# A change to a kernel

A Trainium2 kernel in raw Bass. Each change is traced through the code before it is run; then its result is given, and at the end why.

## The inputs

From the reference program:

~~~python
kernel_name = 'mk_gnn_preln_d4_gnn_r32_5c0426'
~~~

The reference program's inputs, by name, type and shape:

~~~text
x: float32 [3125, 128]
src: int32 [100000]
dst: int32 [100000]
L0_gnn_W: float32 [128, 128]
L0_gnn_b: float32 [128]
L1_gnn_Ws: float32 [3, 128, 128]
L1_gnn_Wd: float32 [3, 128, 128]
L1_gnn_att_s: float32 [3, 4, 32]
L1_gnn_att_d: float32 [3, 4, 32]
L1_gnn_b: float32 [3, 128]
L2_gnn_M_w: float32 [128, 256]
L2_gnn_M_b: float32 [128]
L2_gnn_U_w: float32 [128, 1664]
L2_gnn_U_b: float32 [128]
L2_gnn_bn_gamma: float32 [128]
L2_gnn_bn_beta: float32 [128]
L3_gnn_W1_neigh: float32 [128, 128]
L3_gnn_W1_root: float32 [128, 128]
L3_gnn_b1: float32 [128]
L3_gnn_W2_neigh: float32 [128, 128]
L3_gnn_W2_root: float32 [128, 128]
L3_gnn_b2: float32 [128]
~~~

## The kernel

This version passes the check below. Parts that the changes do not touch are left out, as marked.

~~~python
from contextlib import ExitStack
import concourse.bass as bass
from concourse import mybir
ALU = mybir.AluOpType
ACT = mybir.ActivationFunctionType
F32 = mybir.dt.float32
BF16 = mybir.dt.bfloat16
F16 = mybir.dt.float16
I32 = mybir.dt.int32
P = 128
D = 128
H = 4
C = D // H
HC = C + 1
GATW = H * HC
BIG = 1.5e38
NEG_SLOPE, GAT_EPS = 0.2, 1e-16
LN_EPS, BN_EPS, STD_EPS, PNA_DELTA = 1e-5, 1e-5, 1e-30, 2.5
GAT, PNA = "gat", "pna"
KINDS = [GAT, GAT, GAT, PNA]
SLOTS = 4
BT = 5
HOT_S = 9
GAT_LOGITS = 2
PAIR_ROWS = 5
HALVES = [range(0, 13), range(13, 25)]
HOT_A = 5
BANKS = 7
ROWS_SLOTS = 2
G, W = 512, 16
GJ = G // P
HOTS = 4
CONVS = 4
STATES = 6
DENSE_T = 32
class Pass:
    def __init__(self, number, kind, lane, before):
        self.number, self.kind = number, kind
        self.steps = 7 if kind == PNA else 14
        self.by_pe = {GAT: 2, PNA: 0}[kind]
# ... lines 41 to 60 left out
    def gathered(self, rnd, s):
        n = self.dma_steps(s) * 16
        return self.gathers0[s] + n + rnd * n
    def dma_steps(self, s):
        return self.by_dma - s % 2
    def updated(self, rnd, s):
        n = self.group_updates
        return rnd * (SLOTS * n) + (self.steps0 + (s + 1) * n)
def build(nc, x, src, dst, W0, b0, Ws, Wd, att_s, att_d, gat_b, M_w, M_b, U_w, U_b, gamma, beta,
          W1n, W1r, b1, W2n, W2r, b2, out):
    N, E = x.shape[0], src.shape[0]
    NT = 25
    NN = P * NT
    NB = NT // BT
    TAIL = N - (NT - 1) * P
    MID = N // 2
    LANE = 784
    EP = P * LANE
    LAST_LANE = E - (P - 1) * LANE
# ... lines 80 to 82 left out
    CP = nC // 2
    nS = nC + nT - 1
    STEPS = -(-nS // STATES) * STATES
    QW = NT * W
    DUMP = nT + 4
    LAST_PAIR = E - (CP - 1) * 2 * G
    LATE = 96
# ... lines 90 to 92 left out
    NBK = len(blocks)
    TPB = DENSE_T * W // P
    def tiles(b):
        return range(TPB * b, min(TPB * b + TPB, NT))
# ... lines 97 to 99 left out
    TW = max(p.table_w for p in passes)
    GMAX = max(NT * (2 * TW + D), max(SLOTS * p.steps * p.step_w for p in passes))
    RMAX = max(ROWS_SLOTS * p.steps * p.state_w for p in passes)
    with ExitStack() as ctx:
        def sb(name, shape, dt=F32):
            return ctx.enter_context(nc.sbuf_tensor(name, shape, dt))
        def ps(name, shape):
            return ctx.enter_context(nc.psum_tensor(name, shape, F32))
        def sem(name):
            return ctx.enter_context(nc.semaphore(name))
        table_d = {w: nc.dram_tensor(f"table{w}", (NN, w), F32).ap() for w in {p.table_w for p in passes}}
        rows_d = {w: nc.dram_tensor(f"rows{w}", (EP, w), F32).ap() for w in {p.state_w for p in passes}}
        start_ad_d = nc.dram_tensor("start_ad", (EP + NN, H), F32).ap()
        pe_src_d = nc.dram_tensor("pe_src_d", (LANE // 14 * 2 * P,), F16).ap()
        odd_src_d = nc.dram_tensor("odd_src_d", (LANE // 28 * P,), F16).ap()
        edge_d = nc.dram_tensor("edge_d", (nC, 3 * G), F16).ap()
        A_d = nc.dram_tensor("A_d", (DUMP + STEPS, P, QW), F32).ap()
        SIDE = GMAX + RMAX
        SIDE_W = max(LANE * H, NT * (GATW + H))
        TAB = SIDE + SIDE_W
        TAB_W = NT * 3 * TW // 2
        ROOT = TAB + TAB_W
        ABUF = DENSE_T * QW
        U = 2 * ABUF
        MB = U + NT * D
        BIGW = max(ROOT + NT * D, MB + 2 * DENSE_T * W)
        big = sb("big", [P, BIGW])
# ... lines 127 to 138 left out
        before = sb("before", [P, P])
# ... lines 140 to 177 left out
        Z = sb("Z", [P, 4 * D])
# ... lines 179 to 183 left out
        psT = [ps(f"psT{i}", [P, 512]) for i in range(2)]
# ... lines 185 to 187 left out
        psH = ps("psH", [P, 512])
        psS = ps("psS", [P, 512])
# ... lines 190 to 202 left out
        h1 = pick[:].rearrange("p (t d) -> p t d", d=D)
        def words(at, n):
            return big[:, at:at + n]
        src_g = words(0, 2 * G).bitcast(I32)
# ... lines 207 to 211 left out
        q_t = words(23 * G, 2 * G).bitcast(F16).rearrange("p (k e) -> p k e", k=4)
# ... lines 213 to 218 left out
        iota_q = words(32 * G, QW // 2).bitcast(F16)
# ... lines 220 to 225 left out
        hot_q = words(0, HOTS * GJ * QW // 2).bitcast(BF16).rearrange("p (z j q) -> p z j q", z=HOTS, j=GJ)
        hot_l = words(8 * G, HOTS * GJ * P // 2).bitcast(BF16).rearrange("p (z j q) -> p z j q", z=HOTS, j=GJ)
        state_a = words(10 * G, STATES * QW).rearrange("p (z q) -> p z q", z=STATES)
        assert HOTS * GJ * QW // 2 <= 8 * G and 10 * G + STATES * QW <= 17 * G
        qT = words(TAB, 4 * G).rearrange("p (j t) -> p j t", j=GJ)
        loT = words(TAB + 4 * G, 4 * G).bitcast(BF16).rearrange("p (j t c) -> p j t c", j=GJ, c=2)
        assert TAB + 8 * G <= U
        dist = words(MB, 2 * QW).bitcast(BF16).rearrange("p (z q) -> p z q", z=4)
        w_raw = pick[:, 0:16 * D].rearrange("p (k d) -> p k d", d=D)
        w_d = pick[:, 16 * D:19 * D].rearrange("p (l d) -> p l d", d=D)
        att_sb = pick[:, 19 * D:25 * D].rearrange("p (a l d) -> p a l d", l=3, d=D)
        dlast = lane_e
        PS = LANE // 14 * 2
        PO = LANE // 28
# ... lines 240 to 244 left out
        PW = PAIR_ROWS * P
        GAP = GMAX + ROWS_SLOTS * passes[0].steps * passes[0].state_w
# ... lines 247 to 258 left out
        def gathered_rows(p, s):
            n = p.steps * p.step_w
            return ring[:, s * n:(s + 1) * n].rearrange("p (k w) -> p k w", w=p.step_w)
        def state_rows(p, r):
            n = p.steps * p.state_w
            return ring[:, GMAX + r * n:GMAX + (r + 1) * n].rearrange("p (k w) -> p k w", w=p.state_w)
        def ytab(p):
            return ring[:, 0:NT * p.table_w].rearrange("p (t w) -> p t w", w=p.table_w)
# ... lines 267 to 270 left out
        def ends(p):
            at = GMAX if p.kind == GAT else 0
            return ring[:, at:at + NT * p.state_w].rearrange("p (t w) -> p t w", w=p.state_w)
        assert NT * (GATW + H) <= RMAX
        def pick_t(t):
            return pick[:, P * t:P * t + P]
# ... lines 277 to 284 left out
        const_rdy = sem("const_rdy")
# ... lines 286 to 288 left out
        dve_chain = sem("dve_chain")
        dl_rdy = sem("dl_rdy")
        lanes_rdy = sem("lanes_rdy")
        part_rdy, field_rdy, edge_rdy, edge_out = sem("part_rdy"), sem("field_rdy"), sem("edge_rdy"), sem("edge_out")
        marks_rdy, mark_ps, chunk_rdy, chunk_ps = sem("marks_rdy"), sem("mark_ps"), sem("chunk_rdy"), sem("chunk_ps")
        blk_rdy, c_rdy, edge_t_in = sem("blk_rdy"), sem("c_rdy"), sem("edge_t_in")
        q_rdy, qT_ps, loT_ps, qT_rdy, loT_rdy = sem("q_rdy"), sem("qT_ps"), sem("loT_ps"), sem("qT_rdy"), sem("loT_rdy")
        hot_v, hot_d, hot_s, hot_p = sem("hot_v"), sem("hot_d"), sem("hot_s"), sem("hot_p")
        conv_ps, state_rdy = sem("conv_ps"), sem("state_rdy")
        state_out = [sem(f"state_out{z}") for z in range(STATES)]
        a_in = [sem(f"a_in{z}") for z in range(2)]
        dense_ps, mb_rdy, red_rdy, deg_ps = sem("dense_ps"), sem("mb_rdy"), sem("red_rdy"), sem("deg_ps")
        deg_used, node_out_ps, node_out = sem("deg_used"), sem("node_out_ps"), sem("node_out")
        total_ps = sem("total_ps")
# ... lines 303 to 357 left out
        def dense_weights(m):
            if m == 0:
                return wT[:, 0, :], wT[:, 0, :]
            return w_sage[:, m - 1, 0:D], w_sage[:, m - 1, D:2 * D]
        block = ctx.enter_context(nc.Block())
        @block.sync
        def _(sp):
            def by_tiles(dram, t0, t1):
                return dram[t0 * P:t1 * P, :].rearrange("(t p) w -> p t w", p=P)
# ... lines 367 to 383 left out
                    sp.dma_start(to[p0:p1, :], frm[p0 * LANE:p1 * LANE].rearrange("(p j) -> p j", j=LANE)).then_inc(done, 16)
                sp.dma_start(to[P - 1:P, 0:LAST_LANE].rearrange("p (a j) -> p a j", a=16),
                             frm[(P - 1) * LANE:E].rearrange("(p a j) -> p a j", p=1, a=16)).then_inc(done, 16)
            sp.wait_ge(edge_rdy, 3)
            sp.dma_start(edge_d.rearrange("(p a) w -> p a w", a=2),
                         edge_s[0:CP, :, :, :].rearrange("p a f e -> p a (f e)")).then_inc(edge_out, 16)
            sp.wait_ge(side_cleared, 1)
            sp.dma_start(start_ad_d[0:EP, :].rearrange("(p j) h -> p (j h)", p=P),
                         side[:, 0:LANE * H]).then_inc(zero_in, 16)
            sp.wait_ge(blk_rdy, 1)
            with sp.Fori(0, STEPS // STATES, 1) as rnd:
                for z in range(STATES):
                    sp.wait_ge(state_rdy, rnd * STATES + (z + 1))
                    to = sp.value_load(blk[0:1, bass.ds(rnd * STATES + z, 1)], min_val=0, max_val=DUMP + STEPS - 1)
                    sp.dma_start(A_d[bass.ds(to, 1), :, :].rearrange("b p q -> p (b q)"),
                                 state_a[:, z, :]).then_inc(state_out[z], 16)
            for z in range(STATES):
                sp.wait_ge(state_out[z], 16 * (STEPS // STATES))
            def load_counts(m, b):
                a, n = blocks[b]
                at = NBK * m + b
                z = (at + 1) % 2
                if at >= 2:
                    sp.wait_ge(dense_ps, at - 1)
                if m == 0 and b >= 2:
                    sp.wait_ge(red_rdy, b - 1)
                sp.dma_start(abuf[z][:, 0:n, :], A_d[a:a + n, :, :].rearrange("b p q -> p b q")).then_inc(a_in[z], 16)
# ... lines 411 to 426 left out
                def broadcast_pair(rnd, z):
                    sp.dma_start(src_bc[:, z, 0:P], pe_src_d[bass.ds(rnd * (4 * P * (SLOTS // 2) // 2) + (2 * z + 1) * P, P)
                                                             ].partition_broadcast(P)).then_inc(src_bc_in[z], 16)
# ... lines 430 to 434 left out
                def store(rnd, final=False):
                    for s in range(SLOTS):
                        sp.wait_ge(updated, p.updated(rnd, s))
                        sp.dma_start(lanes[:, bass.ds(rnd * (SLOTS * p.steps) + s * p.steps, p.steps), :],
                                     state_rows(p, s % ROWS_SLOTS)).then_inc(rows_out[s % ROWS_SLOTS], 16)
                        if p.pairs and s % 2 and not final:
                            broadcast_pair(rnd + 1, s // 2)
# ... lines 442 to 458 left out
            sp.wait_ge(zero_in, 16)
            sp.wait_ge(table_out, 16 * NB * len(passes))
            for r in range(ROWS_SLOTS):
                sp.wait_ge(rows_out[r], passes[-1].rows0 + passes[-1].groups // ROWS_SLOTS * 16)
        @block.gpsimd
        def _(pool):
# ... lines 465 to 468 left out
            pool.affine_select(out=ident[:], in_=ident[:], compare_op=ALU.not_equal, fill=1.0, base=0,
                               pattern=[[-1, P]], channel_multiplier=1).then_inc(const_rdy, 1)
            pool.affine_select(out=before[:], in_=before[:], compare_op=ALU.is_ge, fill=1.0, base=0,
                               pattern=[[-1, P]], channel_multiplier=1).then_inc(const_rdy, 1)
            pool.iota(iota_t, [[1, G]], base=0, channel_multiplier=0,
                      allow_small_or_imprecise_dtypes=True).then_inc(const_rdy, 1)
            pool.iota(chunk_id[:], [[1, 2]], base=0, channel_multiplier=2,
                      allow_small_or_imprecise_dtypes=True).then_inc(const_rdy, 1)
            pool.iota(step_id[:], [[P, 4]], base=0, channel_multiplier=1,
                      allow_small_or_imprecise_dtypes=True).then_inc(const_rdy, 1)
            pool.iota(lane_last[:], [[LANE, 2]], base=LANE, channel_multiplier=LANE,
                      allow_small_or_imprecise_dtypes=True).then_inc(const_rdy, 1)
            pool.iota(node_id[:], [[P, NT]], base=0, channel_multiplier=1,
                      allow_small_or_imprecise_dtypes=True).then_inc(const_rdy, 1)
            pool.iota(iota_q, [[1, QW]], base=1, channel_multiplier=0,
                      allow_small_or_imprecise_dtypes=True).then_inc(const_rdy, 1)
            pool.iota(iota_l, [[1, P]], base=0, channel_multiplier=0,
                      allow_small_or_imprecise_dtypes=True).then_inc(const_rdy, 1)
            pool.wait_ge(c_rdy, 1)
            pool.wait_ge(edge_out, 16)
            for k in range(4):
                pool.indirect_dma_start(out=edge_t[:, k, :, :].rearrange("p f e -> p (f e)"), out_offset=None, in_=edge_d,
                                        in_offset=bass.IndirectOffsetOnAxis(ap=c_i[:, k:k + 1], axis=0)
                                        ).then_inc(edge_t_in, 16)
            pool.wait_ge(qT_rdy, 4)
            for t in range(0, STEPS, 2):
                if t >= HOTS:
                    pool.wait_ge(conv_ps, t - HOTS + 1)
                pool.tensor_scalar(hot_q[:, t % HOTS, GJ - 2, :], iota_q, qT[:, GJ - 2, t:t + 1], None,
                                   ALU.is_equal).then_inc(hot_p, 1)
            for p in passes:
                g = p.number
                if p.kind == GAT:
                    if g:
                        pool.wait_ge(ad_in, 16 * g)
                    else:
                        pool.wait_ge(zero_in, 16)
                        pool.wait_ge(index_rdy, 2)
                    for t in range(NT):
                        pool.wait_ge(y_rdy, 2 * NT * p.number + 2 * (t + 1))
                        pool.indirect_dma_start(out=start_ad_d, out_offset=bass.IndirectOffsetOnAxis(
                            ap=start_i[:, t:t + 1], axis=0), in_=ytab(p)[:, t, GATW + H:GATW + 2 * H],
                            in_offset=None).then_inc(ad_scattered, 16)
                pool.wait_ge(table_out, 16 * NB * (p.number + 1))
                table = table_d[p.table_w]
# ... lines 514 to 546 left out
        def _(act):
            def deviations(n):
                for b in range(NB):
                    at = slice(BT * b, BT * (b + 1))
                    act.wait_ge(var_rdy, NB * n + b + 1)
                    nc.scalar.activation(rstd[:, at], mv[:, at, 1], ACT.Sqrt, bias=eps[:, 0:1]).then_inc(std_rdy, 1)
            def normalize(n):
                for b in range(NB):
                    act.wait_ge(norm_rdy, NB * n + b + 1)
                    for t in range(BT * b, BT * (b + 1)):
                        ins = nc.scalar.activation(u[:, t, :], xt[:, t, :], ACT.Relu, bias=shift[:, t:t + 1],
                                                   scale=rstd[:, t:t + 1])
                    ins.then_inc(u_rdy, 1)
            def keep_batch(stage, b):
                k = min(4, NT - 4 * b)
                act.wait_ge(hT_ps, 7 * stage + b + 1)
                nc.scalar.activation(hT[:, 4 * b:4 * b + k, :],
                                     psT[b % 2][:, 0:k * P].rearrange("f (t n) -> f t n", n=P),
                                     ACT.Relu).then_inc(hT_rdy, 1)
            def keep_hT(stage):
                for b in range(7):
                    keep_batch(stage, b)
            def largest(g, b):
                at = slice(BT * b, BT * (b + 1))
                act.wait_ge(ga_in, NB * g + b + 1)
                nc.scalar.activation(sm[:, 1, at, :], sm[:, 1, at, :], ACT.Exp).then_inc(ga_rdy, 1)
            def sums_out(m, b):
                at = NBK * m + b
                n = blocks[b][1] * W
                act.wait_ge(dense_ps, at + 1)
                if at >= 2:
                    act.wait_ge(node_out_ps, NT * ((at - 2) // NBK) + tiles((at - 2) % NBK)[-1] + 1)
                nc.scalar.copy(mb[at % 2][:, 0:n], psT[at % 2][:, 0:n]).then_inc(mb_rdy, 1)
            for to, frm in loads:
                act.dma_start(to, frm).then_inc(w_in, 16)
            act.wait_ge(part_rdy, 1)
            nc.scalar.copy(edge_s[:, :, 0, :], part_i[0].rearrange("p (a e) -> p a e", a=2)).then_inc(edge_rdy, 1)
            act.wait_ge(part_rdy, 2)
            nc.scalar.copy(edge_s[:, :, 2, :], part_i[3].rearrange("p (a e) -> p a e", a=2)).then_inc(edge_rdy, 1)
            deviations(0)
            normalize(0)
            for k in range(4):
                act.wait_ge(loT_ps, k + 1)
                nc.scalar.copy(loT[:, :, k * P:(k + 1) * P, :],
                               psT[1][:].rearrange("p (j t) -> p j t", j=GJ).unsqueeze(3).broadcast_to([P, GJ, P, 2])
                               ).then_inc(loT_rdy, 1)
            act.wait_ge(qT_rdy, 4)
            for t in range(STEPS + 1):
                if t < STEPS:
                    if t >= 4:
                        act.wait_ge(hot_s, t - 3)
                    nc.scalar.activation(dist[:, t % 4, :], iota_q, ACT.Square, bias=qT[:, GJ - 1, t:t + 1],
                                         scale=-1.0).then_inc(hot_d, 1)
                if t >= 1:
                    v = t - 1
                    act.wait_ge(hot_d, v + 1)
                    if v >= HOTS:
                        act.wait_ge(conv_ps, v - HOTS + 1)
                    nc.scalar.activation(hot_q[:, v % HOTS, GJ - 1, :], dist[:, v % 4, :], ACT.Relu, bias=1.0,
                                         scale=-1.0).then_inc(hot_s, 1)
            keep_hT(0)
            for b in range(NBK):
                sums_out(0, b)
            act.wait_ge(deg_rdy, 1)
            nc.scalar.activation(amp[:], deg[:], ACT.Ln, bias=1.0).then_inc(ln_rdy, 1)
            deviations(1)
            act.wait_ge(dense_ps, NBK)
# ... lines 614 to 617 left out
                def rows_of(b):
                    for t in range(4 * b, min(4 * b + 4, NT)):
                        act.wait_ge(y_ps, NT * p.number + t + 1)
                        y, pt = ytab(p), psY[t % 2]
                        nc.scalar.copy(y[:, t, 0:GATW].rearrange("p (h c) -> p h c", h=H)[:, :, 0:C],
                                       pt[:, 0:D].rearrange("p (h c) -> p h c", h=H)).then_inc(y_rdy, 1)
                        nc.scalar.copy(y[:, t, GATW:GATW + 2 * H], pt[:, D:D + 2 * H]).then_inc(y_rdy, 1)
                def high(b):
                    act.wait_ge(y_rdy, 2 * NT * p.number + 10 * (b + 1))
                    nc.scalar.copy(table_s[:, 5 * b:5 * b + 5, 0, 0:w], ytab(p)[:, 5 * b:5 * b + 5, :]).then_inc(hi_rdy, 1)
                def middle(b):
                    act.wait_ge(rest_rdy, p.splits0 + b + 1)
                    nc.scalar.copy(table_s[:, 5 * b:5 * b + 5, 1, 0:w], rest[:, 5 * b:5 * b + 5, 0:w]).then_inc(mid_rdy, 1)
# ... lines 631 to 649 left out
                def window(rnd, s):
                    at = bass.ds(rnd * (SLOTS * p.steps) + s * p.steps, p.steps)
                    z = s % SLOTS
                    nc.scalar.copy(src_win[:, z, 0:p.steps], src_i[:, at]).then_inc(src_rdy, 1)
                    if p.kind == GAT:
                        nc.scalar.copy(links[:, z, :, 1:15], keep[:, 1, at].unsqueeze(1).broadcast_to([P, H, p.steps]))
                    nc.scalar.copy(keep_win[:, z, :, 0:p.steps], keep[:, :, at]).then_inc(keep_rdy, 1)
                def broadcast(q):
                    to, z = src_bc[:, q % 2, :], q % 2
                    act.dma_start(to[:, 0:4 * P], pe_src_d[4 * P * q:4 * P * (q + 1)].partition_broadcast(P)
                                  ).then_inc(src_bc_in[z], 16)
                    act.dma_start(to[:, 4 * P:5 * P], odd_src_d[P * q:P * (q + 1)].partition_broadcast(P)
                                  ).then_inc(src_bc_in[z], 16)
                def own_hots(q, h):
                    act.wait_ge(src_bc_in[q % 2], p.src_bc0 + q // 2 * 32 + 32)
                    if q:
                        act.wait_ge(fetched, p.halves0 + 2 * (q - 1) + h + 1)
                    for t in tiles_a[h]:
                        ins = nc.scalar.activation(hot_of[t], src_bc[:, q % 2, :], ACT.Square,
                                                   bias=node_c[:, t:t + 1], scale=-1.0)
                    ins.then_inc(distant, 1)
                    act.wait_ge(distant, p.halves0 + 2 * q + h + 1)
                    at = hot_a[:, HOT_A * h:HOT_A * (h + 1), :]
                    nc.scalar.activation(at, at, ACT.Relu, bias=1.0, scale=-1.0).then_inc(is_src_rdy, 1)
                def pair_hots(q):
                    act.wait_ge(src_bc_in[q % 2], p.src_bc0 + q // 2 * 16 + 16)
                    if q:
                        act.wait_ge(fetched, p.halves0 + q)
                    for t in range(HOT_S):
                        ins = nc.scalar.activation(is_src[:, t, P:2 * P], src_bc[:, q % 2, 0:P], ACT.Square,
                                                   bias=node_c[:, t:t + 1], scale=-1.0)
                    ins.then_inc(distant, 1)
                    act.wait_ge(distant, p.halves0 + q + 1)
                    nc.scalar.activation(is_src[:, 0:HOT_S, 0:P], is_src[:, 0:HOT_S, P:2 * P], ACT.Relu,
                                         bias=1.0, scale=-1.0).then_inc(is_src_rdy, 1)
# ... lines 685 to 789 left out
        def _(pe):
            def to_features_batch(stage, b):
                if b >= 2:
                    pe.wait_ge(hT_rdy, 7 * stage + b - 1)
                pe.wait_ge(u_rdy, NB * stage + min(4 * b + 3, NT - 1) // BT + 1)
                for t in range(4 * b, min(4 * b + 4, NT)):
                    ins = nc.tensor.transpose(psT[b % 2][:, (t % 4) * P:(t % 4 + 1) * P], u[:, t, :], ident[:])
                ins.then_inc(hT_ps, 1)
            def to_features(stage):
                for b in range(7):
                    to_features_batch(stage, b)
            def neighbour_sums(m, b, rows):
                at = NBK * m + b
                n = blocks[b][1]
                pe.wait_ge(a_in[(at + 1) % 2], 16 * (at // 2 + 1))
                if at >= 2:
                    pe.wait_ge(mb_rdy, at - 1)
                for s in range(NT):
                    ins = nc.tensor.matmul(psT[at % 2][:, 0:n * W].rearrange("f (b w) -> f b w", w=W), rows[:, s, :],
                                           abuf[(at + 1) % 2][:, 0:n, W * s:W * s + W], start=(s == 0), stop=(s == NT - 1))
                ins.then_inc(dense_ps, 1)
            def node_outputs(m, b):
                at = NBK * m + b
                neigh, own = dense_weights(m)
                pe.wait_ge(mb_rdy, at + 1)
                for t in tiles(b):
                    i = NT * m + t
                    if i >= 2:
                        pe.wait_ge(node_out, i - 1)
                    k = t - TPB * b
                    nc.tensor.matmul(psY[i % 2][:, 0:D], mb[at % 2][:, k * P:(k + 1) * P], neigh, start=True, stop=True)
                    nc.tensor.matmul(psY[i % 2][:, D:2 * D], hT[:, t, :], own, start=True, stop=True).then_inc(node_out_ps, 1)
            pe.wait_ge(const_rdy, 9)
            pe.wait_ge(marks_rdy, 1)
            for a in range(2):
                ins = nc.tensor.matmul(psH[:], ones[0:CP, :], marks[0:CP, a, :], start=(a == 0), stop=(a == 1))
            ins.then_inc(mark_ps, 1)
            pe.wait_ge(chunk_rdy, 1)
            for k in range(4):
                ins = nc.tensor.matmul(psS[:, k:k + 1], chunk1[:, k * P:(k + 1) * P], ident[:, 0:1], start=True, stop=True)
            ins.then_inc(chunk_ps, 1)
            pe.wait_ge(w_in, 16 * len(loads))
            for b in range(4):
                if b >= 2:
# ... lines 834 to 837 left out
            pe.wait_ge(wT_rdy, 4)
            pe.wait_ge(edge_t_in, 64)
            for k in range(4):
                pe.wait_ge(q_rdy, k + 1)
                if k:
                    pe.wait_ge(qT_rdy, k)
                for j in range(GJ):
                    ins = nc.tensor.matmul(psT[0][:, j * P:(j + 1) * P], q_t[:, k, j * P:(j + 1) * P], ident_h[:],
                                           start=True, stop=True)
                ins.then_inc(qT_ps, 1)
                if k:
                    pe.wait_ge(loT_rdy, k)
                for j in range(GJ):
                    ins = nc.tensor.matmul(psT[1][:, j * P:(j + 1) * P], edge_t[:, k, 2, j * P:(j + 1) * P], ident_h[:],
                                           start=True, stop=True)
                ins.then_inc(loT_ps, 1)
            for t in range(STEPS):
                pe.wait_ge(hot_v, t + 1)
                if t >= CONVS:
                    pe.wait_ge(state_rdy, t - CONVS + 1)
                for j in range(GJ):
                    if j == GJ - 2 and t % 2 == 0:
                        pe.wait_ge(hot_p, t // 2 + 1)
                    if j == GJ - 1:
                        pe.wait_ge(hot_s, t + 1)
                    ins = nc.tensor.matmul(psC[t % CONVS][:, 0:QW], hot_l[:, t % HOTS, j, :], hot_q[:, t % HOTS, j, :],
                                           start=(j == 0), stop=(j == GJ - 1))
                ins.then_inc(conv_ps, 1)
            pe.wait_ge(state_rdy, STEPS)
            to_features(0)
            pe.wait_ge(dl_rdy, 1)
            nc.tensor.transpose(psH[:, 0:P], dlast[:, 0, :], ident[:]).then_inc(dl_ps, 1)
            pe.wait_ge(pe_cols, 1)
            nc.tensor.transpose(psS[0:PS, 0:P], lane_x[:, 0, 0:PS], ident[:])
            nc.tensor.transpose(psS[0:PO, P:2 * P], lane_x[:, 1, 0:PO], ident[:]).then_inc(pe_src_ps, 1)
            pe.wait_ge(pe_src_rdy, 1)
            pe.wait_ge(hT_rdy, 7)
# ... lines 875 to 890 left out
            nc.tensor.matmul(psS[:, 64:64 + NT], before[:], deg[:], start=True, stop=True)
            nc.tensor.matmul(psS[:, 96:96 + NT], ones[:], deg[:], start=True, stop=True).then_inc(total_ps, 1)
            pe.wait_ge(pick_rdy, NBK)
            for t in range(NT):
# ... lines 895 to 974 left out
                    def node_sum(t):
                        n = P if t < NT - 1 else TAIL
                        pe.wait_ge(pna_rdy, t + 1)
                        return nc.tensor.matmul(psS[:, 0:D], ones[0:n, :], hbn[0:n, t, :], start=(t == 0), stop=(t == NT - 1))
# ... lines 979 to 1009 left out
            def back_to_features(b):
                bank = [psL, psZ][b % 2]
                if b >= 2:
                    pe.wait_ge(h1T_rdy, b - 1)
                pe.wait_ge(h1_rdy, tiles(b)[-1] + 1)
                for t in tiles(b):
                    k = t - TPB * b
                    ins = nc.tensor.transpose(bank[:, k * P:(k + 1) * P], h1[:, t, :], ident[:])
                ins.then_inc(h1T_ps, 1)
# ... lines 1019 to 1032 left out
        def _(dve):
            v = nc.vector
            chain = [0]
            def link(ins):
                chain[0] += 1
                ins.then_inc(dve_chain, 1)
                dve.wait_ge(dve_chain, chain[0])
            def over_heads(a, n):
                return a.unsqueeze(len(a.shape)).broadcast_to(list(a.shape) + [n])
            def over_feats(a):
                return a.unsqueeze(2).broadcast_to([P, a.shape[1], D])
            def over_tiles(a, n):
                return a.unsqueeze(1).broadcast_to([P, n, D])
            def moments(b):
                for t in range(BT * b, BT * (b + 1)):
                    ins = v.bn_stats(stats[:, t, :], xt[:, t, :])
                link(ins)
                for t in range(BT * b, BT * (b + 1)):
                    ins = v.bn_aggr(mv[:, t, :], stats[:, t, :])
                ins.then_inc(var_rdy, 1)
            def scales(norm):
                for b in range(NB):
                    at = slice(BT * b, BT * (b + 1))
                    dve.wait_ge(std_rdy, NB * norm + b + 1)
                    link(v.reciprocal(rstd[:, at], rstd[:, at]))
                    v.scalar_tensor_tensor(shift[:, at], mv[:, at, 0], -1.0, rstd[:, at],
                                           ALU.mult, ALU.mult).then_inc(norm_rdy, 1)
# ... lines 1060 to 1068 left out
            def fields():
                dve.wait_ge(dst_g_in, 48)
                v.tensor_single_scalar(part_i[0], dst_g, 4, op=ALU.arith_shift_right).then_inc(part_rdy, 1)
                v.tensor_single_scalar(part_i[1], dst_g, W - 1, op=ALU.bitwise_and).then_inc(field_rdy, 1)
                dve.wait_ge(src_g_in, 48)
                v.tensor_single_scalar(part_i[3], src_g, P - 1, op=ALU.bitwise_and).then_inc(part_rdy, 1)
                v.tensor_single_scalar(part_i[2], src_g, 7, op=ALU.arith_shift_right).then_inc(field_rdy, 1)
                dve.wait_ge(field_rdy, 1)
                v.tensor_scalar(dlow, part_i[1], 1.0, None, ALU.add).then_inc(field_rdy, 1)
                dve.wait_ge(field_rdy, 3)
                v.scalar_tensor_tensor(edge_s[:, :, 1, :], part_i[2].rearrange("p (a e) -> p a e", a=2), float(W),
                                       dlow.rearrange("p (a e) -> p a e", a=2), ALU.mult, ALU.add).then_inc(edge_rdy, 1)
            def path():
                dve.wait_ge(part_rdy, 1)
                dve.wait_ge(const_rdy, 9)
                link(v.tensor_copy(pos[:, 0:2], part_i[0].rearrange("p (a e) -> p a e", a=2)[:, :, 0]))
                link(v.tensor_scalar(pos[:, 2:4], chunk_id[:], 1.0, None, ALU.min))
                link(v.tensor_tensor(pos[:, 0:2], pos[:, 0:2], pos[:, 2:4], ALU.mult))
                link(v.tensor_tensor(pos[:, 0:2], pos[:, 0:2], chunk_id[:], ALU.add))
                for a in range(2):
                    ins = v.tensor_scalar(marks[:, a, :], iota_t, pos[:, a:a + 1], None, ALU.is_equal)
                ins.then_inc(marks_rdy, 1)
                v.tensor_copy(ident_h[:], ident[:])
                dve.wait_ge(mark_ps, 1)
                link(v.tensor_copy(mark, psH[:]))
                v.tensor_tensor_scan(chunk1, ones[:, 0:1].broadcast_to([P, G]), mark, 0.0, ALU.mult, ALU.add).then_inc(chunk_rdy, 1)
                dve.wait_ge(chunk_rdy, 1)
                link(v.scalar_tensor_tensor(blk_t[:, 0:STEPS], chunk1[:, 0:STEPS], float(DUMP - 1), mark[:, 1:STEPS + 1],
                                            ALU.add, ALU.mult))
                link(v.tensor_tensor(blk_t[:, 0:STEPS], blk_t[:, 0:STEPS], iota_t[:, 0:STEPS], ALU.add))
                link(v.scalar_tensor_tensor(blk_t[:, 0:STEPS], blk_t[:, 0:STEPS], 1.0, chunk1[:, 0:STEPS],
                                            ALU.add, ALU.subtract))
                dve.wait_ge(chunk_ps, 1)
                link(v.tensor_scalar(c_f, psS[:, 0:4], -1.0, None, ALU.add))
                v.tensor_copy(c_i, c_f).then_inc(c_rdy, 1)
                v.tensor_copy(blk[:, 0:STEPS], blk_t[:, 0:STEPS]).then_inc(blk_rdy, 1)
                link(v.tensor_tensor(T_c, step_id[:], c_f, ALU.subtract))
            def columns():
                dve.wait_ge(edge_t_in, 64)
                for k in range(4):
                    v.scalar_tensor_tensor(q_t[:, k, :], edge_t[:, k, 0, :], T_c[:, k:k + 1], edge_t[:, k, 1, :],
                                           ALU.is_equal, ALU.mult).then_inc(q_rdy, 1)
                for k in range(4):
                    dve.wait_ge(qT_ps, k + 1)
                    v.tensor_copy(qT[:, :, k * P:(k + 1) * P],
                                  psT[0][:].rearrange("p (j t) -> p j t", j=GJ)).then_inc(qT_rdy, 1)
            def counts():
                link(v.memset(state_a[:, STATES - 1, :], 0.0))
                def hots(t):
                    if t >= HOTS:
                        dve.wait_ge(conv_ps, t - HOTS + 1)
                    v.tensor_tensor(hot_l[:, t % HOTS, :, :].rearrange("p j (l c) -> p j l c", c=2),
                                    iota_l.rearrange("p (l c) -> p l c", c=2).unsqueeze(1).broadcast_to([P, GJ, P // 2, 2]),
                                    loT[:, :, t, :].unsqueeze(2).broadcast_to([P, GJ, P // 2, 2]), ALU.is_equal)
                    for j in range(GJ - 1 if t % 2 else GJ - 2):
                        ins = v.tensor_scalar(hot_q[:, t % HOTS, j, :], iota_q, qT[:, j, t:t + 1], None, ALU.is_equal)
                    ins.then_inc(hot_v, 1)
                dve.wait_ge(qT_rdy, 4)
                dve.wait_ge(loT_rdy, 4)
                hots(0)
                hots(1)
                for t in range(STEPS):
                    if t + 2 < STEPS:
                        hots(t + 2)
                    dve.wait_ge(conv_ps, t + 1)
                    if t:
                        dve.wait_ge(state_rdy, t)
                    if t >= STATES:
                        dve.wait_ge(state_out[t % STATES], 16 * (t // STATES))
                    v.scalar_tensor_tensor(state_a[:, t % STATES, :], state_a[:, (t - 1) % STATES, :], mark[:, t:t + 1],
                                           psC[t % CONVS][:, 0:QW], ALU.mult, ALU.add).then_inc(state_rdy, 1)
            def weights():
                for b in range(4):
                    dve.wait_ge(wT_ps, b + 1)
                    v.tensor_copy(wT[:, 4 * b:4 * b + 4, :],
                                  psT[b % 2][:].rearrange("p (k d) -> p k d", d=D)).then_inc(wT_rdy, 1)
                dve.wait_ge(w_in, 16 * len(loads))
                link(v.tensor_tensor(att_sb[:, 0, :, :], att_sb[:, 0, :, :], w_att[:, :, 0:D], ALU.mult))
                link(v.tensor_tensor(att_sb[:, 1, :, :], att_sb[:, 1, :, :], w_d, ALU.mult))
                for k in range(2):
                    for n in range(3):
                        link(v.reduce_sum(w_att[:, n, D + H * k:D + H * (k + 1)],
                                          att_sb[:, k, n, :].rearrange("p (h c) -> p h c", h=H), mybir.AxisListType.X))
            def lanes():
                dve.wait_ge(src_in, 64)
                link(v.tensor_scalar(node_c[:], node_id[:], -float(MID), None, ALU.add))
                v.tensor_scalar(lane_x[:, 0, 0:PS].rearrange("p (g k) -> p g k", k=2),
                                src_i[:].rearrange("p (g n) -> p g n", n=14)[:, :, 12:14], -float(MID), None, ALU.add)
                v.tensor_scalar(lane_x[:, 1, 0:PO], src_i[:].rearrange("p (g n) -> p g n", n=28)[:, :, 25], -float(MID),
                                None, ALU.add).then_inc(pe_cols, 1)
                dve.wait_ge(dst_in, 64)
                v.tensor_copy(dlast[:, 0, :], dst_i[:, LANE - 1:LANE].broadcast_to([P, P])).then_inc(dl_rdy, 1)
                link(v.memset(keep[:, 0, 0:1], 0.0))
                link(v.tensor_tensor(keep[:, 0, 1:LANE], dst_i[:, 1:LANE], dst_i[:, 0:LANE - 1], ALU.is_equal))
                link(v.tensor_scalar(keep[:, 1, :], keep[:, 0, :], -0.5, 2 * BIG, ALU.add, ALU.mult))
                link(v.tensor_scalar(fresh[:], keep[:, 0, :], -1.0, 1.0, ALU.mult, ALU.add))
                v.tensor_copy(dfirst_i[:], dst_i[:, 0:1]).then_inc(lanes_rdy, 1)
                dve.wait_ge(lanes_rdy, 1)
                dve.wait_ge(pe_src_ps, 1)
                v.tensor_copy(odd_src, psS[0:PO, P:2 * P])
                v.tensor_copy(pe_src, psS[0:PS, 0:P]).then_inc(pe_src_rdy, 1)
                dve.wait_ge(dl_ps, 1)
                link(v.tensor_copy(dlast[:, 1, :], psH[:, 0:P]))
                link(v.memset(same[:, 0, 0:1], 0.0))
                link(v.tensor_tensor(same[:, 0, 1:P], dlast[:, 1, 1:P], dlast[:, 1, 0:P - 1], ALU.is_equal))
                v.tensor_scalar(same[:, 1, :], same[:, 0, :], -0.5, 2 * BIG, ALU.add, ALU.mult)
                v.memset(e_b[:], -BIG)
                v.memset(links_all[:], -BIG).then_inc(lanes_rdy, 1)
            fields()
            path()
            weights()
            dve.wait_ge(x_in, 48)
            for b in range(NB):
                moments(b)
            scales(0)
            columns()
            counts()
            lanes()
            dve.wait_ge(lanes_rdy, 2)
            def degrees(b):
                n = blocks[b][1]
                dve.wait_ge(a_in[(b + 1) % 2], 16 * (b // 2 + 1))
                if b >= 2:
                    dve.wait_ge(deg_ps, b - 1)
                v.reduce_sum(reds[b % 2][:, 0:n * W].rearrange("p (b w) -> p b w", w=W),
                             abuf[(b + 1) % 2][:, 0:n, :].rearrange("p b (s w) -> p b w s", w=W),
                             mybir.AxisListType.X).then_inc(red_rdy, 1)
            def segments(b):
# ... lines 1197 to 1205 left out
                link(v.tensor_copy(deg[:, at], psS[:, 32 + at.start:32 + at.stop]))
                v.tensor_scalar(tmp[:, 0, at], deg[:, at], 1.0, None, ALU.max).then_inc(deg_used, 1)
                pk = pick[:, a:a + n]
                link(v.tensor_scalar(pk, since[:, 0:n], lane_last[:, 0:1], None, ALU.is_lt))
# ... lines 1210 to 1320 left out
                def own_hots(q, h):
                    dve.wait_ge(src_bc_in[q % 2], p.src_bc0 + q // 2 * 32 + 32)
                    if q:
                        dve.wait_ge(fetched, p.halves0 + 2 * (q - 1) + h + 1)
                    for t in tiles_v[h]:
                        ins = v.tensor_scalar(hot_of[t], src_bc[:, q % 2, :], node_c[:, t:t + 1], None, ALU.is_equal)
                    ins.then_inc(is_src_v_rdy, 1)
                def pair_hots(q):
                    dve.wait_ge(src_bc_in[q % 2], p.src_bc0 + q // 2 * 16 + 16)
                    if q:
                        dve.wait_ge(fetched, p.halves0 + q)
                    for t in range(HOT_S, NT):
                        ins = v.tensor_scalar(is_src[:, t, 0:P], src_bc[:, q % 2, 0:P], node_c[:, t:t + 1], None,
                                              ALU.is_equal)
                    ins.then_inc(is_src_v_rdy, 1)
# ... lines 1336 to 1357 left out
                        def after(n):
                            dve.wait_ge(chained, n)
                        edges = bass.ds(rnd * (SLOTS * p.steps) + s * p.steps, p.steps)
                        def flat(a):
                            return a.rearrange("p h k -> p (h k)")
                        def by_edge(a):
                            return a.rearrange("p h k -> p k h")
# ... lines 1365 to 1560 left out
_INS = ["x", "src", "dst", "L0_gnn_W", "L0_gnn_b", "L1_gnn_Ws", "L1_gnn_Wd", "L1_gnn_att_s", "L1_gnn_att_d", "L1_gnn_b",
        "L2_gnn_M_w", "L2_gnn_M_b", "L2_gnn_U_w", "L2_gnn_U_b", "L2_gnn_bn_gamma", "L2_gnn_bn_beta",
        "L3_gnn_W1_neigh", "L3_gnn_W1_root", "L3_gnn_b1", "L3_gnn_W2_neigh", "L3_gnn_W2_root", "L3_gnn_b2"]
def kernel(**inputs):
# ... lines 1565 to 1570 left out
    for name in _INS:
        a = _np.ascontiguousarray(inputs[name])
        arrays[f"in_{name}_dram"] = a
        args.append(nc.dram_tensor(f"in_{name}_dram", a.shape, _mybir.dt.from_np(a.dtype), kind="ExternalInput").ap())
    x = inputs["x"]
    args.append(nc.dram_tensor("out_0_dram", tuple(x.shape), _mybir.dt.float32, kind="ExternalOutput").ap())
# ... lines 1577 to 1580 left out
~~~

## The check

Each version is built for the chip and then run in the instruction-level simulator with its race detector on. The run must end, and the outputs must be finite and agree with the reference within bounds. A version can fail by a data race, a semaphore race, a deadlock, NaN or inf, wrong values, a read of memory that it has not written, or a refusal by the build. The simulator fills memory that was never written with NaN and refuses most reads of bytes that still belong to an earlier tile. The race detector takes semaphore waits and drains, with what follows from them, as order. Queue order serves between TensorE's matmuls and transposes, except in the row-tile case below; on another engine it does not order a compute instruction's write after an earlier compute instruction's read, whatever the distance. It also counts as data races, when nothing orders them, two engines on one PSUM bank and 32-partition quadrant, reads included; two matmuls from different row tiles of one tiling mode into one bank and quadrant; and two Pool instructions in which different Q7 cores both read or both write the same 16 partitions, the cores being counted from each operand's start partition. A wait on an engine's compute instruction covers its earlier compute instructions. Most reads of SBUF or PSUM bytes last written under another tensor's name are refused, padding included.

## Change 1, to the kernel above

~~~diff
--- before.py
+++ after.py
@@ -31,6 +31,8 @@
 GJ = G // P
 HOTS = 4
 CONVS = 4
+FEATS = 4
+CHUNK = 10
 STATES = 6
 DENSE_T = 32
 class Pass:
@@ -109,6 +111,8 @@
             return ctx.enter_context(nc.semaphore(name))
         table_d = {w: nc.dram_tensor(f"table{w}", (NN, w), F32).ap() for w in {p.table_w for p in passes}}
         rows_d = {w: nc.dram_tensor(f"rows{w}", (EP, w), F32).ap() for w in {p.state_w for p in passes}}
+        feats_d = nc.dram_tensor("feats_d", (4 * P, FEATS, (GJ - 1) * P), F16).ap()
+        col_feats_d = nc.dram_tensor("col_feats_d", (FEATS, NT * W), F16).ap()
         start_ad_d = nc.dram_tensor("start_ad", (EP + NN, H), F32).ap()
         pe_src_d = nc.dram_tensor("pe_src_d", (LANE // 14 * 2 * P,), F16).ap()
         odd_src_d = nc.dram_tensor("odd_src_d", (LANE // 28 * P,), F16).ap()
@@ -230,7 +234,22 @@
         qT = words(TAB, 4 * G).rearrange("p (j t) -> p j t", j=GJ)
         loT = words(TAB + 4 * G, 4 * G).bitcast(BF16).rearrange("p (j t c) -> p j t c", j=GJ, c=2)
         assert TAB + 8 * G <= U
-        dist = words(MB, 2 * QW).bitcast(BF16).rearrange("p (z q) -> p z q", z=4)
+        FE = (GJ - 1) * P
+        feats = words(10 * G, 4 * FEATS * FE // 2).bitcast(F16).rearrange("p (k f e) -> p k f e", k=4, f=FEATS)
+        tens = words(16 * G, FE).bitcast(I32)
+        assert 4 * FEATS * FE // 2 <= 6 * G
+        step_feats = [words(17 * G + z * (CHUNK * FE // 2), CHUNK * FE // 2).bitcast(F16).rearrange("p (t e) -> p t e", e=FE)
+                      for z in range(2)]
+        assert 17 * G + CHUNK * FE <= 25 * G
+        col_tens = words(U, QW).bitcast(I32)
+        col_made = words(U + QW, FEATS * QW // 2).bitcast(F16).rearrange("p (f q) -> p f q", f=FEATS)
+        col_feats = words(MB, QW // 2).bitcast(F16)
+        psD = [psT[0], psT[1], psH, psS]
+        def quarters(t):
+            return range(2 - t % 2, GJ)
+        dist0 = [0]
+        for t in range(STEPS):
+            dist0.append(dist0[-1] + len(quarters(t)))
         w_raw = pick[:, 0:16 * D].rearrange("p (k d) -> p k d", d=D)
         w_d = pick[:, 16 * D:19 * D].rearrange("p (l d) -> p l d", d=D)
         att_sb = pick[:, 19 * D:25 * D].rearrange("p (a l d) -> p a l d", l=3, d=D)
@@ -293,7 +312,9 @@
         marks_rdy, mark_ps, chunk_rdy, chunk_ps = sem("marks_rdy"), sem("mark_ps"), sem("chunk_rdy"), sem("chunk_ps")
         blk_rdy, c_rdy, edge_t_in = sem("blk_rdy"), sem("c_rdy"), sem("edge_t_in")
         q_rdy, qT_ps, loT_ps, qT_rdy, loT_rdy = sem("q_rdy"), sem("qT_ps"), sem("loT_ps"), sem("qT_rdy"), sem("loT_rdy")
-        hot_v, hot_d, hot_s, hot_p = sem("hot_v"), sem("hot_d"), sem("hot_s"), sem("hot_p")
+        hot_v, hot_s, dist_ps = sem("hot_v"), sem("hot_s"), sem("dist_ps")
+        feats_rdy, feats_out, step_feats_in = sem("feats_rdy"), [sem(f"feats_out{k}") for k in range(4)], [sem(f"step_feats_in{z}") for z in range(2)]
+        col_feats_rdy, col_feats_out, col_feats_in = sem("col_feats_rdy"), sem("col_feats_out"), sem("col_feats_in")
         conv_ps, state_rdy = sem("conv_ps"), sem("state_rdy")
         state_out = [sem(f"state_out{z}") for z in range(STATES)]
         a_in = [sem(f"a_in{z}") for z in range(2)]
@@ -387,6 +408,13 @@
             sp.wait_ge(edge_rdy, 3)
             sp.dma_start(edge_d.rearrange("(p a) w -> p a w", a=2),
                          edge_s[0:CP, :, :, :].rearrange("p a f e -> p a (f e)")).then_inc(edge_out, 16)
+            sp.wait_ge(col_feats_rdy, 1)
+            sp.dma_start(col_feats_d.rearrange("(o f) q -> o f q", o=1), col_made[0:1, :, :]).then_inc(col_feats_out, 16)
+            sp.wait_ge(col_feats_out, 16)
+            sp.dma_start(col_feats[0:FEATS, :], col_feats_d).then_inc(col_feats_in, 16)
+            for k in range(4):
+                sp.wait_ge(feats_rdy, k + 1)
+                sp.dma_start(feats_d[k * P:(k + 1) * P, :, :], feats[:, k, :, :]).then_inc(feats_out[k], 16)
             sp.wait_ge(side_cleared, 1)
             sp.dma_start(start_ad_d[0:EP, :].rearrange("(p j) h -> p (j h)", p=P),
                          side[:, 0:LANE * H]).then_inc(zero_in, 16)
@@ -490,12 +518,6 @@
                 pool.indirect_dma_start(out=edge_t[:, k, :, :].rearrange("p f e -> p (f e)"), out_offset=None, in_=edge_d,
                                         in_offset=bass.IndirectOffsetOnAxis(ap=c_i[:, k:k + 1], axis=0)
                                         ).then_inc(edge_t_in, 16)
-            pool.wait_ge(qT_rdy, 4)
-            for t in range(0, STEPS, 2):
-                if t >= HOTS:
-                    pool.wait_ge(conv_ps, t - HOTS + 1)
-                pool.tensor_scalar(hot_q[:, t % HOTS, GJ - 2, :], iota_q, qT[:, GJ - 2, t:t + 1], None,
-                                   ALU.is_equal).then_inc(hot_p, 1)
             for p in passes:
                 g = p.number
                 if p.kind == GAT:
@@ -583,27 +605,31 @@
             nc.scalar.copy(edge_s[:, :, 0, :], part_i[0].rearrange("p (a e) -> p a e", a=2)).then_inc(edge_rdy, 1)
             act.wait_ge(part_rdy, 2)
             nc.scalar.copy(edge_s[:, :, 2, :], part_i[3].rearrange("p (a e) -> p a e", a=2)).then_inc(edge_rdy, 1)
-            deviations(0)
-            normalize(0)
             for k in range(4):
                 act.wait_ge(loT_ps, k + 1)
                 nc.scalar.copy(loT[:, :, k * P:(k + 1) * P, :],
                                psT[1][:].rearrange("p (j t) -> p j t", j=GJ).unsqueeze(3).broadcast_to([P, GJ, P, 2])
                                ).then_inc(loT_rdy, 1)
-            act.wait_ge(qT_rdy, 4)
-            for t in range(STEPS + 1):
-                if t < STEPS:
-                    if t >= 4:
-                        act.wait_ge(hot_s, t - 3)
-                    nc.scalar.activation(dist[:, t % 4, :], iota_q, ACT.Square, bias=qT[:, GJ - 1, t:t + 1],
-                                         scale=-1.0).then_inc(hot_d, 1)
-                if t >= 1:
-                    v = t - 1
-                    act.wait_ge(hot_d, v + 1)
-                    if v >= HOTS:
-                        act.wait_ge(conv_ps, v - HOTS + 1)
-                    nc.scalar.activation(hot_q[:, v % HOTS, GJ - 1, :], dist[:, v % 4, :], ACT.Relu, bias=1.0,
-                                         scale=-1.0).then_inc(hot_s, 1)
+            def load_feats(c):
+                n = min(CHUNK, STEPS - CHUNK * c)
+                for k in range(CHUNK * c // P, (CHUNK * c + n - 1) // P + 1):
+                    act.wait_ge(feats_out[k], 16)
+                act.dma_start(step_feats[c % 2][0:FEATS, 0:n, :],
+                              feats_d[CHUNK * c:CHUNK * c + n, :, :].rearrange("t f e -> f t e")).then_inc(step_feats_in[c % 2], 16)
+            act.wait_ge(edge_t_in, 64)
+            act.wait_ge(qT_ps, 4)
+            load_feats(0)
+            load_feats(1)
+            for t in range(STEPS):
+                for n, j in enumerate(quarters(t)):
+                    act.wait_ge(dist_ps, dist0[t] + n + 1)
+                    if n == 0 and t >= HOTS:
+                        act.wait_ge(conv_ps, t - HOTS + 1)
+                    nc.scalar.activation(hot_q[:, t % HOTS, j, :], psD[(dist0[t] + n) % 4][:, 0:QW], ACT.Relu).then_inc(hot_s, 1)
+                if t % CHUNK == CHUNK - 1 and CHUNK * (t // CHUNK + 2) < STEPS:
+                    load_feats(t // CHUNK + 2)
+            deviations(0)
+            normalize(0)
             keep_hT(0)
             for b in range(NBK):
                 sums_out(0, b)
@@ -851,15 +877,30 @@
                     ins = nc.tensor.matmul(psT[1][:, j * P:(j + 1) * P], edge_t[:, k, 2, j * P:(j + 1) * P], ident_h[:],
                                            start=True, stop=True)
                 ins.then_inc(loT_ps, 1)
+            def squares(t):
+                if t % CHUNK == 0:
+                    c = t // CHUNK
+                    pe.wait_ge(step_feats_in[c % 2], 16 * (c // 2 + 1))
+                for n, j in enumerate(quarters(t)):
+                    d = dist0[t] + n
+                    if d >= 4:
+                        pe.wait_ge(hot_s, d - 3)
+                    e = j - 1
+                    nc.tensor.matmul(psD[d % 4][:, 0:QW], step_feats[t // CHUNK % 2][0:FEATS, t % CHUNK, e * P:(e + 1) * P],
+                                     col_feats[0:FEATS, :], start=True, stop=True).then_inc(dist_ps, 1)
+            pe.wait_ge(qT_rdy, 4)
+            pe.wait_ge(loT_rdy, 4)
+            pe.wait_ge(col_feats_in, 16)
+            squares(0)
             for t in range(STEPS):
+                if t + 1 < STEPS:
+                    squares(t + 1)
                 pe.wait_ge(hot_v, t + 1)
                 if t >= CONVS:
                     pe.wait_ge(state_rdy, t - CONVS + 1)
                 for j in range(GJ):
-                    if j == GJ - 2 and t % 2 == 0:
-                        pe.wait_ge(hot_p, t // 2 + 1)
-                    if j == GJ - 1:
-                        pe.wait_ge(hot_s, t + 1)
+                    if j == quarters(t)[0]:
+                        pe.wait_ge(hot_s, dist0[t + 1])
                     ins = nc.tensor.matmul(psC[t % CONVS][:, 0:QW], hot_l[:, t % HOTS, j, :], hot_q[:, t % HOTS, j, :],
                                            start=(j == 0), stop=(j == GJ - 1))
                 ins.then_inc(conv_ps, 1)
@@ -1103,6 +1144,26 @@
                 v.tensor_copy(c_i, c_f).then_inc(c_rdy, 1)
                 v.tensor_copy(blk[:, 0:STEPS], blk_t[:, 0:STEPS]).then_inc(blk_rdy, 1)
                 link(v.tensor_tensor(T_c, step_id[:], c_f, ALU.subtract))
+            def plane(tens, q, f):
+                link(v.tensor_scalar(tens, q, 1.0 / 16, None, ALU.mult))
+                link(v.scalar_tensor_tensor(f[3], tens, -16.0, q, ALU.mult, ALU.add))
+                link(v.tensor_copy(f[2], tens))
+                link(v.tensor_tensor(f[1], f[2], f[2], ALU.mult))
+                link(v.tensor_tensor(f[0], f[3], f[3], ALU.mult))
+                link(v.tensor_tensor(f[1], f[1], f[0], ALU.add))
+            def column_plane():
+                dve.wait_ge(const_rdy, 9)
+                f = [col_made[:, k, :] for k in range(FEATS)]
+                plane(col_tens, iota_q, f)
+                link(v.tensor_scalar(f[0], f[1], -1.0, 1.0, ALU.mult, ALU.add))
+                link(v.memset(f[1], -1.0))
+                v.tensor_scalar(f[2], f[2], 2.0, None, ALU.mult)
+                v.tensor_scalar(f[3], f[3], 2.0, None, ALU.mult).then_inc(col_feats_rdy, 1)
+            def edge_plane(k):
+                q = q_t[:, k, P:GJ * P]
+                f = [feats[:, k, n, :] for n in range(FEATS)]
+                plane(tens, q, f)
+                v.tensor_scalar(f[0], q, 1.0, None, ALU.min).then_inc(feats_rdy, 1)
             def columns():
                 dve.wait_ge(edge_t_in, 64)
                 for k in range(4):
@@ -1112,21 +1173,27 @@
                     dve.wait_ge(qT_ps, k + 1)
                     v.tensor_copy(qT[:, :, k * P:(k + 1) * P],
                                   psT[0][:].rearrange("p (j t) -> p j t", j=GJ)).then_inc(qT_rdy, 1)
+                    dve.wait_ge(q_rdy, k + 1)
+                    if k == 0:
+                        dve.wait_ge(edge_out, 16)
+                    edge_plane(k)
             def counts():
-                link(v.memset(state_a[:, STATES - 1, :], 0.0))
                 def hots(t):
                     if t >= HOTS:
                         dve.wait_ge(conv_ps, t - HOTS + 1)
                     v.tensor_tensor(hot_l[:, t % HOTS, :, :].rearrange("p j (l c) -> p j l c", c=2),
                                     iota_l.rearrange("p (l c) -> p l c", c=2).unsqueeze(1).broadcast_to([P, GJ, P // 2, 2]),
                                     loT[:, :, t, :].unsqueeze(2).broadcast_to([P, GJ, P // 2, 2]), ALU.is_equal)
-                    for j in range(GJ - 1 if t % 2 else GJ - 2):
+                    for j in range(quarters(t)[0]):
                         ins = v.tensor_scalar(hot_q[:, t % HOTS, j, :], iota_q, qT[:, j, t:t + 1], None, ALU.is_equal)
                     ins.then_inc(hot_v, 1)
                 dve.wait_ge(qT_rdy, 4)
                 dve.wait_ge(loT_rdy, 4)
                 hots(0)
                 hots(1)
+                for k in range(4):
+                    dve.wait_ge(feats_out[k], 16)
+                link(v.memset(state_a[:, STATES - 1, :], 0.0))
                 for t in range(STEPS):
                     if t + 2 < STEPS:
                         hots(t + 2)
@@ -1174,15 +1241,16 @@
                 v.tensor_scalar(same[:, 1, :], same[:, 0, :], -0.5, 2 * BIG, ALU.add, ALU.mult)
                 v.memset(e_b[:], -BIG)
                 v.memset(links_all[:], -BIG).then_inc(lanes_rdy, 1)
+            column_plane()
             fields()
             path()
             weights()
+            columns()
+            counts()
             dve.wait_ge(x_in, 48)
             for b in range(NB):
                 moments(b)
             scales(0)
-            columns()
-            counts()
             lanes()
             dve.wait_ge(lanes_rdy, 2)
             def degrees(b):
~~~

### Trace

1. Hunks in order.
- Constants `FEATS = 4`, `CHUNK = 10`.
- DRAM `feats_d` and `col_feats_d`.
- `dist` goes. New views of `big` are `feats` at 10G, `tens` at 16G, `step_feats[0/1]` from 17G, `col_tens`/`col_made` at U, and `col_feats` at MB. `psD` names banks psT0, psT1, psH, psS. `quarters` and `dist0` are new.
- Semaphores `hot_d`, `hot_p` go. `dist_ps`, `feats_*`, `step_feats_in`, `col_feats_*` arrive.
- SP: stores column features, reloads them, stores four `feats` blocks.
- Pool: the `hot_q` quarter loop goes.
- ACT: `load_feats`, Relu from `psD` into `hot_q`; `deviations(0)`/`normalize(0)` move later.
- PE: `squares` and new `hot_s` waits.
- DVE: `plane`, `column_plane`, `edge_plane`, moved memset, new order of phases.

2. Sizes, in words. G = 512, QW = 400, FE = 384. `feats` is 4·4·384/2 = 3072 = 6G, so 10G..16G. `tens` is 384 words, 8192..8576, below 17G = 8704. Each `step_feats` slot is 10·384/2 = 1920 words: z=0 is 8704..10624 and z=1 is 10624..12544, i.e. up to 24.5G. The assert compares 17G+3840 = 12544 with 25G and holds. `q_t` is unchanged at `words(23*G, 2*G)`, 11776..12800, so slot 1 overlaps it. That has to be ordered.

3. Column plane. DVE waits `const_rdy` 9, which covers `iota_q`. Each dependent op is linked. The two last writes to f[2] and f[3] are made before the inc; the wait on the last covers the earlier one. SP stores after `col_feats_rdy` 1, waits `col_feats_out` 16, reloads partitions 0..3, and PE waits `col_feats_in` 16. The DRAM read-after-write is therefore closed by the completion semaphore.

4. Values. Column features are 1−|q|², −1, 2b, 2a. Edge features are min(q,1), |q|², b, a. The product is 1−distance² for a valid edge, and Relu gives 1 or 0. For q = 0, the split is 0,0, so features are all 0 and the product is 0. With q ≤ 400, `tens` ≤ 25, and squares sum below 2048, exact in F16. The remainder stays consistent whichever way the int conversion rounds.

5. PE and PSUM. Even steps have quarters 2,3 and odd steps 1,2,3, so `dist0` = 0,2,5,7,10. At d=4 PE waits `hot_s` 1, so ACT has read bank 0; in general bank d%4 is reused after the read of d−4. Before the first use, `qT_rdy` 4 and `loT_rdy` 4 close psT0 and psT1. psH was read for `mark`, psS for `c_f`, both earlier on DVE than `qT_rdy`. Operands are F16 on partitions 0..3 and the output is F32 in 400 of 512 columns: legal.

6. Could this loop deadlock? `squares(t+1)` at its last matmul needs at most `hot_s` = dist0[t+1]−1. Those Relus need `conv_ps` t−3, already given. DVE's `hots(t+2)` needs `conv_ps` t−1. SP's store loop supplies `state_out`. No cycle shows.

7. Hot writes: ACT waits `conv_ps` t−HOTS+1 at n == 0; DVE does likewise. PE's `hot_v` wait covers DVE's quarters 0 (and 1 on even t), and `hot_s` dist0[t+1] covers the rest.

8. Later chunk loads. `load_feats(2)` is issued after t = 9, when ACT has waited `dist_ps` 25, so PE has finished reading slot 0. `step_feats_in` is one semaphore per slot, and PE's waits are 16·(c//2+1). No two loads of one slot are in flight.

9. Now the first loads against `q_t`. Chunk 1 covers steps 10..19, so k runs over 10//128 = 0 to 19//128 = 0. The load therefore waits only `feats_out[0]` 16, plus the waits ahead of it on ACT: `part_rdy` 2, `loT_ps` 4, `edge_t_in` 64, `qT_ps` 4. It writes partitions 0..3, words 10624..12544. Its t-slot 9 is 10624+9·192 = 12352..12544.

10. Who still reads there? `q_t[:, k]` is 256 words: k=0 at 11776, k=1 at 12032, k=2 at 12288..12544, k=3 at 12544. `edge_plane(k)` reads `q_t[:, k, P:GJ*P]`; for k=2 that is words 12352..12544, exactly chunk 1's last slot.

11. Is `edge_plane(2)` before that DMA? DVE's `columns()` order is copy 2 (`qT_rdy` 3), then `edge_plane(2)`, then copy 3 (`qT_rdy` 4). PE at k=3 waits `q_rdy` 4 and `qT_rdy` 3, then gives `qT_ps` 4. So `qT_ps` 4 covers `edge_plane(1)` and copy 2, not `edge_plane(2)`. `loT_ps` 4 adds only `loT_rdy` 3, from ACT. `feats_out[0]` covers only `feats_rdy` 1, i.e. `edge_plane(0)`. ACT has no wait on `feats_rdy` 3 or `feats_out[2]` before `load_feats(1)`. The DVE reads of `q_t[:, 2]` and the ACT-issued DMA write are unordered on partitions 0..3.

12. Do k=0, 1 or 3 suffer too? `edge_plane(0)` and `(1)` are covered by `qT_rdy` 3 through PE. k=3 starts at 12544, beyond the slot. PE's own reads of all `q_t` end by `qT_ps` 4. Only k=2 is open, through all of its `plane` reads up to `v.tensor_scalar(f[0], q, 1.0, None, ALU.min)`.

13. Remaining places. The `state_a` memset waits on all four `feats_out`, closing 10G..16G. `edge_t`'s place is in omitted lines; its readers finish by `q_rdy` 4 and `loT_ps` 4, both ahead of the loads. The moved `normalize(0)` writes `u` after the column source was stored.

14. Weighing. The unordered pair of steps 9 to 11 rests entirely on printed lines: a DMA write over bytes DVE may still read. A detector that takes only semaphore order should report it, even if the DMA's latency lets DVE finish first in time. Wrong values would be a consequence on a worse schedule, and come later. The forecast is a data race.

Verdict before the run: it fails with a data race (chance of passing: 7 in 100).

### Result

The version failed with a data race.

~~~text
RaceCondition: Single-core race (core 0)
WRITE(big) without proper synchronization with prior op READ(big) which is DVE instruction #76, but this WRITE is only synchronized with DVE instructions through #74. The current op is SDMA packets on HWDGE queue of Activation (qActDynamicHW) engines 0,1,2,3 (#21 on engine 0).
Prior Instruction I-33206 : DVE TensorScalarPtr wait:S[dve_chain]>=40 out=[dt.float16@big_set+14464:[[59648, 128], [1, 384]]] in=[dt.int32@big_set+8192:[[29824, 128], [1, 384]], -16, dt.float16@big_set+24704:[[59648, 128], [1, 384]]] op0=AluOpType.mult reverse0=False op1=AluOpType.add reverse1=False apply_transpose=False is_tensor_scalar_addr=False is_scalar_tensor_tensor=True is_tensor_tensor_scan=False negate_second_output=False  update:S[dve_chain]++1
Current Instruction I-2495 : ACT DMACopy wait:S[feats_out0]>=16 out=[dt.float16@big_set+21248:[[59648, 4], [384, 10], [1, 384]]] in=[dt.float16@feats_d_set+15360:[[384, 4], [1536, 10], [1, 384]]] queue=qActDynamicHW mode=Copy oob_is_err=True cce_op=AluOpType.bypass single_packet=False ant_dge_precooked=True  update:S[step_feats_in1]+=16
~~~

## Trying a fix

Step 11 found this. DVE #76 reads f16 24704, word 12352 of `q_t[:, 2]`; I-2495 is `load_feats(1)`, writing f16 21248 to 25088. DVE is ordered only through #74. `load_feats(1)` must wait for `edge_plane(2)`: `feats_rdy` 3.

~~~diff
--- before.py
+++ after.py
@@ -620,4 +620,5 @@
             act.wait_ge(qT_ps, 4)
             load_feats(0)
+            act.wait_ge(feats_rdy, 3)
             load_feats(1)
             for t in range(STEPS):
~~~

The third `feats_rdy` increment sits on the last instruction of `edge_plane(2)`, so the wait covers all its `q_t` reads; `q_t[:, 3]` starts where slot 1 ends. That increment needs `qT_ps` 3 and no later ACT work, so no cycle arises. No space changes. The main risk is a second fault behind this one, in left-out views of `big` or in the moved phases. Chance of passing: 80 in 100.

The patched version passed the check.

The run confirms that the wait for `feats_rdy` 3 orders the reported pair, and that no second fault shows in the check; the patched version was not run on a chip. The patch cures the fault and keeps both slots and `CHUNK = 10`. It gives up only the overlap of chunk 1's load with `edge_plane(2)`: the Relu loop needs `dist_ps`, hence `qT_rdy` 4, which follows `edge_plane(2)` on DVE anyway.

## Why change 1 failed

The rule comes from the check: a DMA write must be ordered after an earlier DVE read of the same bytes by semaphores. The change added both sides of the pair: `edge_plane`, which reads `q_t` on DVE, and `step_feats`, a DMA-filled buffer over part of `q_t`, whose assert allowed `25 * G`, beyond the start of `q_t` at 23G.

A chip would be exposed: the Trainium skill's page "Trainium Architecture — The Big Picture" says that the engines run in parallel and synchronize only through semaphores, and in the failing version no semaphore wait ahead of this DMA covered the read. Actual corruption was not run.

The trace in hindsight. The deciding steps were 9 to 12, and they hold: the overlap with slot 1, the missing wait, and k = 2 as the one open case. The pass of the patched version, which waits for the third `feats_rdy` and no more, bears out step 12 on k = 3; for k = 0 and 1 the report does, since DVE #74, two before the second instruction of `edge_plane(2)`, is copy 2. The doubt in step 14, whether the checker would object despite the DMA latency, is settled: it did. The `edge_t` remark in step 13 rests on left-out lines for the address.

To carry over. When a change lays a DMA-filled buffer over a live region, compare the two byte ranges. Then, for each iteration of the region's reader that touches shared bytes, find the order, direct or through other engines, that puts its last read before the first load into those bytes.
